# A change to a kernel

A Trainium2 kernel in raw Bass. Each change is traced through the code before it is run; then its result is given, and at the end why.

## The inputs

From the reference program:

~~~python
kernel_name = 'mk_xattn_ffn_d1_seqx_r4_ca4cc9'
~~~

The reference program's inputs, by name, type and shape:

~~~text
x: float32 [2, 512, 256]
ctx_1024: float32 [2, 1024, 256]
L0_xattn_W_Q: float32 [256, 256]
L0_xattn_b_Q: float32 [256]
L0_xattn_W_K: float32 [256, 256]
L0_xattn_b_K: float32 [256]
L0_xattn_W_V: float32 [256, 256]
L0_xattn_b_V: float32 [256]
L0_xattn_W_O: float32 [256, 256]
L0_xattn_b_O: float32 [256]
L0_ffn_router_w: float32 [8, 256]
L0_ffn_router_bias: float32 [8]
L0_ffn_sw1: float32 [256, 512]
L0_ffn_sw3: float32 [256, 512]
L0_ffn_sw2: float32 [512, 256]
L0_ffn_ew1: float32 [8, 256, 256]
L0_ffn_ew2: float32 [8, 256, 256]
~~~

## The kernel

This version passes the check below. Parts that the changes do not touch are left out, as marked.

~~~python
from contextlib import ExitStack
import concourse.bass as bass
from concourse import mybir
F32 = mybir.dt.float32
F32R = mybir.dt.float32r
BF16 = mybir.dt.bfloat16
ALU = mybir.AluOpType
ACT = mybir.ActivationFunctionType
AX = mybir.AxisListType
P = 128
B, S, T, D = 2, 512, 1024, 256
NH, DK = 16, 16
NE, HS = 8, 512
N = 512
KT = D // P
GH = 4
NG = B * NH // GH
HG = NH // GH
QT = S // P
KP = T // P // 2
UG = GH * KP
NU = NG * UG
LEAD = 20
TERMS = 6
KROWS = TERMS * DK
EPS = 1e-5
SLOTS = 3
# ... lines 28 to 34 stand in the diff
            ("K", 0, 1, 0), ("K", 0, 1, 1), ("Q", 0, 1, 0)] + [("V", 0, i, 0) for i in range(4)]
    jobs += [("T", 1, 0, 0), ("T", 1, 1, 0)]
# ... lines 37 to 39 left out
    NJ = len(jobs)
    kq_jobs = [j for j in jobs if j[0] in "KQ"]
    kq_of = {j: c for c, j in enumerate(kq_jobs)}
    def job_frees(i, upto):
        return sum(1 for n in range(upto) if n % 4 == i)
    def around_unit(n):
# ... lines 46 to 71 left out
        if n == 6 * UG + 8:
            todo += [("xpose2", 0)]
# ... lines 74 to 87 stand in the diff
            steps.append(("unit", n))
        steps += around_unit(n)
    pairs = [(tb, k) for tb in range(2) for k in range(4 + NE)]
    steps += [("h", 0), ("h", 1), ("sums", NG - 1), ("norm", NG - 1), ("h", 2), ("h", 3), ("oproj", 1)]
    for p in range(4, len(pairs)):
        tb, k = pairs[p]
# ... lines 94 to 100 left out
        elif k > 4:
            steps.append(("y", tb * (NE + 1) + k - 4))
# ... lines 103 to 115 stand in the diff
    def entry_of_pair(p):
        tb, k = pairs[p]
        return tb * (4 + 2 * NE) + (k if k < 4 else 4 + 2 * (k - 4))
    NSW = 6
# ... lines 120 to 122 left out
    EARLY = NSW + EW
# ... lines 124 to 128 left out
    with ExitStack() as ctx:
        def sb(name, shape, dt):
            return ctx.enter_context(nc.sbuf_tensor(name, shape, dt))
        def sem(name):
# ... lines 133 to 140 stand in the diff
        WH = sb("WH", [P, 10, N], F32R)
        XT = sb("XT", [P, 8, N], F32R)
        PB = sb("PB", [P, PR, 2 * N], F32)
        VA = sb("VA", [P, B, 8, NH, DK + 1], F32)
        QS = [sb(f"QS{i}", [P, GH, S], BF16) for i in range(SLOTS)]
        KS = [sb(f"KS{i}", [P, GH, T], BF16) for i in range(SLOTS)]
# ... lines 147 to 158 stand in the diff
        stats = sb("stats", [P, 8, 6], F32)
        mv = sb("mv", [P, 8, 2], F32)
        ve = sb("ve", [P, 8], F32)
        lnv = sb("lnv", [P, 8], F32)
        rstd0 = sb("rstd0", [P, 8], F32)
# ... lines 164 to 171 stand in the diff
        desc = sb("desc", [P, NE], F32)
        comb = sb("comb", [P, 8, NE], F32)
        sums16 = sb("sums16", [P, GH * N // P], F32)
        rsum16 = sb("rsum16", [P, GH * N // P], F32)
        xn = KS[2][:, :, :].bitcast(F32).rearrange("p a b -> p (a b)").rearrange("p (t d) -> p t d", d=D)
        craw = PB[:, 0:4, :].rearrange("p a b -> p (a b)").rearrange("p (k t) -> p k t", k=KT)
        wraw = PB[:, 4:6, :].rearrange("p a b -> p (a b)").rearrange("p (w k n) -> p w k n", w=4, k=KT)
        woraw = PB[:, 6, :].rearrange("p (g n) -> p g n", g=HG)
# ... lines 180 to 185 left out
        xt_hl = [XT[:, 4 * i:4 * i + 4, :].rearrange("p (k b) n -> p k b n", b=2) for i in range(2)]
# ... lines 187 to 194 left out
        ks_d = nc.dram_tensor("ks_d", (B, 2, 3, 2, DK, GH, T), BF16, kind="Internal").ap()
        ld_x = sem("ld_x")
# ... lines 197 to 204 stand in the diff
        acc_zero = sem("acc_zero")
        var_ready = sem("var_ready")
# ... lines 207 to 212 left out
        pool_split = sem("pool_split")
        pool_chain = sem("pool_chain")
        jobs_done = sem("jobs_done")
        job_free = [sem(f"job_free{i}") for i in range(4)]
        xt_hi = sem("xt_hi")
        kq_hi = sem("kq_hi")
        kq_mid = sem("kq_mid")
        kq_split = sem("kq_split")
        kq_stored = [sem(f"kq_stored{c}") for c in range(len(kq_jobs))]
        stk_loaded = [sem(f"stk_loaded{i}") for i in range(SLOTS)]
        bias_loaded = [sem(f"bias_loaded{i}") for i in range(2)]
        ring_full = sem("ring_full")
        ring_empty = sem("ring_empty")
        negm_ready = sem("negm_ready")
        scores_done = sem("scores_done")
        exp_done = sem("exp_done")
        pv_done = sem("pv_done")
        u_ready = sem("u_ready")
# ... lines 231 to 235 left out
        t2_hi = sem("t2_hi")
        rt_logits = sem("rt_logits")
        su_loaded = sem("su_loaded")
        su_recip = sem("su_recip")
        ru_loaded = sem("ru_loaded")
        ru_zero = sem("ru_zero")
        bvw_added = sem("bvw_added")
        rt_exp = sem("rt_exp")
        h_full = sem("h_full")
# ... lines 245 to 254 stand in the diff
        def _(sp):
            cT = ctxT.rearrange("(k p) t -> p k t", p=P)
            sp.dma_start(wraw[:, WK], wkT.rearrange("(k p) n -> p k n", p=P)).then_inc(ld_w[WK], 16)
            for tb in range(2):
                sp.dma_start(craw[:, :, tb * N:(tb + 1) * N], cT[:, :, tb * N:(tb + 1) * N]).then_inc(ld_ctx[tb], 16)
            sp.dma_start(x_sb[:, :, :], x.rearrange("(t p) d -> p t d", p=P)).then_inc(ld_x, 16)
            sp.dma_start(wraw[:, WQ], wqT.rearrange("(k p) n -> p k n", p=P)).then_inc(ld_w[WQ], 16)
            sp.dma_start(wraw[:, WV], wvT.rearrange("(k p) n -> p k n", p=P)).then_inc(ld_w[WV], 16)
            sp.dma_start(craw[:, :, T:], cT[:, :, T:]).then_inc(ld_ctx[2], 16)
            def load_stack(g):
                b, hg, s = g // HG, g % HG, g % SLOTS
                if hg % 2 == 0:
                    for c in range(kq_count(b, hg // 2), kq_count(b, hg // 2) + 3):
                        sp.wait_ge(kq_stored[c], 16)
# ... lines 269 to 275 stand in the diff
                    sp.dma_start(QS[s][rows, :, :].rearrange("r j t -> r (j t)"),
                                 qs_d[b, hg // 2, 3 - n:4 - n, hg % 2].rearrange("o d j t -> o d (j t)")
                                 .broadcast_to([n, DK, GH * S])).then_inc(stk_loaded[s], 16)
# ... lines 279 to 282 left out
            def load_bias(g):
                sp.wait_ge(ring_empty, ring_at[("negmax", g)] + 1)
                for c in range(2):
# ... lines 286 to 291 stand in the diff
                if c >= 4:
                    dst = dst.rearrange("p (k n) -> p k n", k=2)
                sp.dma_start(dst, chunk_src(c)).then_inc(wraw_loaded[c % 2], 16)
# ... lines 295 to 310 stand in the diff
                if g + SLOTS < NG:
                    load_stack(g + SLOTS)
                sp.wait_ge(u_ready, g + 1)
# ... lines 314 to 323 stand in the diff
        @block.gpsimd
        def _(pool):
            k = 0
# ... lines 327 to 334 stand in the diff
            pool.wait_ge(const_step, 3)
# ... lines 336 to 341 left out
            pool.wait_ge(consts, 1 + NE + 3)
# ... lines 343 to 358 stand in the diff
            pool.memset(KS[2][KROWS:KROWS + 2, :, :], 1.0).then_inc(ones2, 1)
            pool.wait_ge(ones2, 1)
            pool.wait_ge(xn_ready, 8)
            pool.wait_ge(bvw_added, 1)
            for t in range(8):
                pool.tensor_tensor(x_sb[:, t, :], x_sb[:, t, :], bo_sb[:, :], ALU.add).then_inc(bo_added, 1)
            def split_chunk(c):
                pool.wait_ge(wraw_loaded[c % 2], 16 * (c // 2 + 1))
                if c < NSW:
                    hi, lo = SWH[:, c, 0:N], SWH[:, c, N:]
                else:
                    s = (c - NSW) % EW
                    hi, lo = R1[:, s, 0:N], R1[:, s, N:]
                    if c == NSW:
# ... lines 373 to 385 stand in the diff
                split_chunk(c)
        @block.scalar
        def _(act):
            chain = [0]
            def link(ins):
# ... lines 391 to 407 stand in the diff
                act.activation(rstd0[:, :], lnv[:, :], ACT.Exp, scale=-0.5).then_inc(rstd_guess, 1)
            def split_high(i):
                it = splits[i]
                if it[0] == "w":
                    act.wait_ge(ld_w[it[1]], 16)
                    act.activation(w_hl[it[1]][0], wraw[:, it[1]], ACT.Copy).then_inc(split_hi, 1)
# ... lines 414 to 417 left out
            def job(n):
                kind, b, m, tb = jobs[n]
                if kind == "T":
                    act.wait_ge(jobs_done, n + 1)
                    act.activation(xt_hl[0][:, m, b, :], bank[n % 4][:, :], ACT.Copy).then_inc(xt_hi, 1)
                if kind == "V":
                    act.wait_ge(jobs_done, n + 1)
                    act.activation(VA[:, b, 2 * m:2 * m + 2, :, 0:DK],
                                   bank[n % 4].rearrange("p (t h d) -> p t h d", t=2, h=NH), ACT.Copy)\
                       .then_inc(job_free[n % 4], 1)
                if kind in "KQ":
# ... lines 429 to 452 stand in the diff
                if p == 0:
                    act.wait_ge(pv_done, 2 * (NU // 4 - 1))
# ... lines 455 to 461 left out
            for st in steps:
# ... lines 463 to 471 left out
                elif st[0] == "evac":
# ... lines 473 to 476 left out
                    else:
                        act.wait_ge(kq_split, len(kq_jobs))
                        act.wait_ge(acc_zero, 1)
                    act.activation(U, acc, ACT.Copy).then_inc(u_ready, 1)
                elif st[0] == "norm":
                    g = st[1]
                    act.wait_ge(ring_empty, ring_at[("sums", g)] + 1)
# ... lines 484 to 501 stand in the diff
                    act.activation(rt[:, 1, 4 * b:4 * b + 4], rt[:, 0, 4 * b:4 * b + 4], ACT.Exp, scale=-1.0)\
# ... lines 503 to 506 left out
        def _(dve):
            chain = [0]
            def link(ins):
# ... lines 510 to 516 stand in the diff
                link(last)
                for t in tiles:
                    last = dve.bn_aggr(mv[:, t, :], stats[:, t, :])
                link(last)
                dve.tensor_scalar(ve[:, :], mv[:, :, 1], EPS, None, ALU.add).then_inc(var_ready, 1)
# ... lines 522 to 540 left out
            def job(n):
                kind, b, m, tb = jobs[n]
                if kind == "T":
                    i = 2 * b + m
                    dve.wait_ge(xt_hi, i + 1)
                    dve.tensor_tensor(xt_hl[1][:, m, b, :], bank[n % 4][:, :], raw(xt_hl[0][:, m, b, :]), ALU.subtract)\
                        .then_inc(job_free[n % 4], 1)
                if kind in "KQ":
# ... lines 549 to 559 stand in the diff
                b = st[1]
                ts = slice(4 * b, 4 * b + 4)
                (lg, e_, s_, sel_, eq, w_, oh, oh2, both, prod) = (rt[:, i, ts] for i in range(10))
# ... lines 563 to 577 stand in the diff
                rbv = rb_sb[:, :].rearrange("p (o e) -> p o e", o=1)
# ... lines 579 to 602 left out
            def hidden(p):
                tb, k = pairs[p]
                for i in range(1 if k < 4 else 2):
# ... lines 606 to 609 left out
                    if k < 4:
# ... lines 611 to 648 stand in the diff
            def xt_low(i, b, src):
# ... lines 650 to 657 stand in the diff
                    dve.wait_ge(ld_x, 16)
# ... lines 659 to 663 left out
                        normalise(t)
# ... lines 665 to 697 stand in the diff
                elif st[0] == "recip":
# ... lines 699 to 701 left out
                    dve.reciprocal(rsum16[:, :], sums16[:, :]).then_inc(su_recip, 1)
# ... lines 703 to 714 stand in the diff
                    add_y(st[1])
        @block.tensor
        def _(pe):
# ... lines 718 to 721 left out
            def job(n):
                kind, b, m, tb = jobs[n]
                o = bank[n % 4]
# ... lines 725 to 732 stand in the diff
                elif kind == "T":
# ... lines 734 to 751 left out
                else:
                    pe.wait_ge(split_lo, 5 if b == 0 else 7)
                    for t in range(2):
                        c0 = b * T + (2 * m + t) * P
                        for kt in range(KT):
# ... lines 757 to 770 stand in the diff
                elif st[0] == "unit":
# ... lines 772 to 775 left out
                    if r == 0:
                        pe.wait_ge(bias_loaded[g % 2], 32 * (g // 2 + 1))
# ... lines 778 to 811 stand in the diff
                                         nhl[:, g % 2, qt].rearrange("p c j -> p (c j)"), identb[:, :],
                                         start=True, stop=True)
                    last.then_inc(ring_full, 1)
                elif st[0] == "pv":
# ... lines 816 to 822 stand in the diff
                            else:
                                pe.wait_ge(acc_zero, 1)
                    b, hg = g // HG, g % HG
                    for j in range(GH):
                        last = pe.matmul(acc[32 * j:32 * j + DK + 1, :], VA[:, b, 2 * kp + kk, GH * hg + j, :],
                                         PB[:, (4 * q + j) % PR, kk * N:(kk + 1) * N],
                                         start=(kp == 0 and kk == 0), stop=(kp == KP - 1 and kk == 1))
# ... lines 830 to 885 stand in the diff
                        else:
# ... lines 887 to 898 left out
                    r.then_inc(h_full, 1)
# ... lines 900 to 912 stand in the diff
                            else:
                                w, c0 = R1[:, (2 * (tb * NE + k - 1) + 1) % EW, :], i * D
# ... lines 915 to 921 stand in the diff
    return sum(1 for i in range(p + 1) if i % 2 == p % 2 and pairs[i][1] < 4)
_OUTS = [((1024, 256), 'float32')]
def kernel(**inputs):
# ... lines 925 to 928 left out
    nc = _bacc.Bacc("TRN2", target_bir_lowering=False, num_devices=1)
# ... lines 930 to 943 stand in the diff
    arrays, args = {}, []
    for name, v in data.items():
        v = _np.ascontiguousarray(v)
        arrays[f"in_{name}_dram"] = v
        args.append(nc.dram_tensor(f"in_{name}_dram", v.shape, _mybir.dt.from_np(v.dtype), kind="ExternalInput").ap())
    args.append(nc.dram_tensor("out_0_dram", (B * S, D), F32, kind="ExternalOutput").ap())
# ... lines 950 to 952 left out
~~~

## The check

Each version is built for the chip and then run in the instruction-level simulator with its race detector on. The run must end, and the outputs must be finite and agree with the reference within bounds. A version can fail by a data race, a semaphore race, a deadlock, NaN or inf, wrong values, a read of memory that it has not written, or a refusal by the build. The simulator fills memory that was never written with NaN and refuses most reads of bytes that still belong to an earlier tile. The race detector takes semaphore waits and drains, with what follows from them, as order. Queue order serves between TensorE's matmuls and transposes, except in the row-tile case below; on another engine it does not order a compute instruction's write after an earlier compute instruction's read, whatever the distance. It also counts as data races, when nothing orders them, two engines on one PSUM bank and 32-partition quadrant, reads included; two matmuls from different row tiles of one tiling mode into one bank and quadrant; and two Pool instructions in which different Q7 cores both read or both write the same 16 partitions, the cores being counted from each operand's start partition. A wait on an engine's compute instruction covers its earlier compute instructions. Most reads of SBUF or PSUM bytes last written under another tensor's name are refused, padding included.

## Change 1, to the kernel above

~~~diff
--- before.py
+++ after.py
@@ -28,7 +28,7 @@
 PR = 8
 HR = 7
 EW = 6
-def xattn_ffn(nc, x, ctxT, bqkT, wqT, wkT, wvT, bvT, woT, bo, rwT, rbias, sw1, sw3, sw2, ew1, ew2, out):
+def xattn_ffn(nc, x, ctxT, wqT, wkT, wvT, woP, smalls, bias_rows, sw1, sw3, sw2, ew1, ew2, out):
     splits = [("w", 0), ("c", 0, 0), ("c", 0, 1), ("w", 1), ("w", 2), ("c", 1, 0), ("c", 1, 1)]
     NSP = len(splits)
     jobs = [("K", 0, 0, 0), ("K", 0, 0, 1), ("T", 0, 0, 0), ("T", 0, 1, 0), ("Q", 0, 0, 0),
@@ -74,14 +74,19 @@
         if n == 6 * UG + 13:
             todo += [("router", 0)]
         return todo
-    steps = [("split", i) for i in range(3)] + [("stats", 0), ("split", 3), ("job", 0), ("job", 1), ("norm1", 0)]
-    steps += [("job", 2), ("job", 3), ("job", 4), ("split", 4), ("job", 5), ("norm1", 1), ("split", 5), ("split", 6)]
+    steps = [("split", i) for i in range(3)] + [("stats", 0), ("job", 0), ("job", 1), ("mid", 0), ("norm1", 0)]
+    steps += [("split", 3), ("mid", 1), ("job", 2), ("job", 3), ("mid", 2), ("mid", 3), ("job", 4), ("split", 4)]
+    steps += [("job", 5), ("mid", 4), ("norm1", 1), ("job", 6), ("mid", 5), ("split", 5), ("job", 7), ("mid", 6)]
+    steps += [("split", 6), ("mid", 7)]
     m = 0
-    for n in range(6, NJ):
+    for n in range(8, NJ):
         steps.append(("job", n))
-        if n >= 11:
-            for m in range(2 * (n - 11), min(2 * (n - 11) + 2, UG)):
-                steps.append(("max", m))
+        if m < UG and n >= 9:
+            steps.append(("max", m))
+            m += 1
+        if n > 8:
+            steps.append(("mid", n - 1))
+    steps += [("mid", NJ - 1), ("clear",)] + [("max", i) for i in range(m, UG)]
     steps += [("negmax", 0)] + [("max", m) for m in range(UG, LEAD)]
     for n in range(NU + 6):
         if n < NU:
@@ -103,13 +108,10 @@
         elif k == 0:
             steps.append(("y", tb * (NE + 1) - 1))
     steps.append(("y", 2 * (NE + 1) - 1))
-    ring_at, NR, turn_at = {}, 0, {}
+    ring_at = {}
     for st in steps:
-        if st[0] in ("max", "negmax", "sums", "oproj") or st in (("xpose2", 0), ("router", 0)):
-            ring_at[st] = NR
-            NR += 2 if st[0] in ("max", "oproj", "xpose2") else 1
-        elif st[0] in ("y", "xpose2", "router"):
-            turn_at[st] = len(turn_at)
+        if st[0] in ("max", "negmax", "sums", "oproj", "xpose2", "router", "y"):
+            ring_at[st] = len(ring_at)
     def y_of_entry(i):
         tb, k = i // (4 + 2 * NE), i % (4 + 2 * NE)
         return tb * (NE + 1) + (0 if k < 4 else 1 + (k - 4) // 2)
@@ -133,8 +135,7 @@
             return ctx.enter_context(nc.semaphore(name))
         psum = ctx.enter_context(nc.psum_tensor("psum", [P, 8, N], F32))
         bank = [psum[:, i, :] for i in range(8)]
-        ring = bank[4:7]
-        acc = bank[7]
+        acc = bank[3]
         x_sb = sb("x_sb", [P, 8, D], F32)
         R1 = sb("R1", [P, 8, 1024], F32R)
         SWH = sb("SWH", [P, NSW, 1024], F32R)
@@ -147,12 +148,14 @@
         RAW = sb("RAW", [P, 2, N], F32)
         TMP = sb("TMP", [P, 4, N], F32)
         PARTS = sb("PARTS", [P, 2, 3, N], BF16)
-        bv_sb = sb("bv_sb", [P, HG], F32)
-        bo_sb = sb("bo_sb", [P, D], F32)
-        bqk = sb("bqk", [P, 4], F32)
-        rw_raw = sb("rw_raw", [P, KT, NE], F32)
+        parts = [PARTS[:, 0], PARTS[:, 1],
+                 RAW[:, :, :].bitcast(BF16).rearrange("p a b -> p (a b)")[:, 0:3 * N].rearrange("p (i n) -> p i n", i=3)]
+        small = sb("small", [P, 4 + HG + KT * NE], F32)
+        bqk, bv_sb = small[:, 0:4], small[:, 4:4 + HG]
+        rw_raw = small[:, 4 + HG:].rearrange("p (k e) -> p k e", k=KT)
+        rows = sb("rows", [P, D + NE], F32)
+        bo_sb, rb_sb = rows[:, 0:D], rows[:, D:]
         rw = sb("rw", [P, 2, KT, NE], F32R)
-        rb_sb = sb("rb_sb", [P, NE], F32)
         ident = sb("ident", [P, P], F32)
         identb = sb("identb", [P, P], BF16)
         sel = sb("sel", [P, P], F32)
@@ -164,8 +167,7 @@
         nt1 = sb("nt1", [P, 8], F32)
         nt2 = sb("nt2", [P, 8], F32)
         rstd = sb("rstd", [P, 8], F32)
-        mx = sb("mx", [P, 2, GH, QT, 2], F32)
-        negm = sb("negm", [P, GH, QT], F32)
+        negm = sb("negm", [P, 2, GH, QT], F32)
         nhl = sb("nhl", [P, 2, QT, 2, GH], BF16)
         one8 = sb("one8", [P, 4 * NE], F32)
         rs = sb("rs", [P, 8, 8], F32)
@@ -197,8 +199,8 @@
         ld_ctx = [sem(f"ld_ctx{i}") for i in range(3)]
         ld_w = [sem(f"ld_w{w}") for w in range(3)]
         ld_wo = sem("ld_wo")
-        ld_bias = sem("ld_bias")
-        ld_rw = sem("ld_rw")
+        ld_small = sem("ld_small")
+        ld_rows = sem("ld_rows")
         consts = sem("consts")
         const_step = sem("const_step")
         ones2 = sem("ones2")
@@ -245,10 +247,10 @@
         h_free = [sem(f"h_free{i}") for i in range(2)]
         g_ready = sem("g_ready")
         ht_ready = sem("ht_ready")
-        turn_full = sem("turn_full")
-        turn_free = sem("turn_free")
         stored = sem("stored")
         block = ctx.enter_context(nc.Block())
+        def ring_bank(st, i=0):
+            return bank[4 + 2 * (ring_at[st] % 2) + i]
         def kq_count(b, m):
             return 3 * (2 * b + m)
         @block.sync
@@ -269,7 +271,7 @@
                 if g == 2:
                     sp.wait_ge(jobs_done, jobs.index(("T", 1, 1, 0)) + 1)
                 if g >= SLOTS:
-                    sp.wait_ge(scores_done, UG * (g - SLOTS + 1))
+                    sp.wait_ge(scores_done, 2 * UG * (g - SLOTS + 1))
                 row = 0
                 for n in (3, 2, 1):
                     rows = slice(row, row + n * DK)
@@ -286,6 +288,8 @@
                     sp.dma_start(QS[g % SLOTS][KROWS + c:KROWS + c + 1, :, :],
                                  nrow[GH * c:GH * c + GH, g % 2, :]).then_inc(bias_loaded[g % 2], 16)
             def load_chunk(c):
+                if c == 0:
+                    sp.wait_ge(kq_stored[11], 16)
                 if c >= 2:
                     sp.wait_ge(w_split, c - 1)
                 dst = RAW[:, c % 2, :]
@@ -295,16 +299,15 @@
             for c, (kind, b, m, tb) in enumerate(kq_jobs):
                 sp.wait_ge(kq_split, c + 1)
                 dst = qs_d[b, m] if kind == "Q" else ks_d[b, m, :, :, :, :, tb * N:(tb + 1) * N]
-                sp.dma_start(dst.rearrange("p l d j t -> (l d j) p t"), PARTS[:, c % 2, :, :])\
+                sp.dma_start(dst.rearrange("p l d j t -> (l d j) p t"), parts[c % 3])\
                     .then_inc(kq_stored[c], 16)
                 if c == 2:
                     load_stack(0)
+                if c == 4:
                     load_stack(1)
-                if c == 5:
+                if c == 8:
                     load_stack(2)
             load_bias(0)
-            for c in range(EARLY):
-                load_chunk(c)
             for g in range(NG):
                 if g + 1 < NG:
                     load_bias(g + 1)
@@ -314,10 +317,12 @@
                 sp.dma_start(sums16[:, :], U[DK::32, :]).then_inc(su_loaded, 16)
                 sp.wait_ge(su_recip, g + 1)
                 sp.dma_start(RU[DK::32, :], rsum16[:, :]).then_inc(ru_loaded, 16)
+                for c in range(2 * g, min(2 * g + 2, EARLY)):
+                    load_chunk(c)
             for c in range(EARLY, NCH):
                 load_chunk(c)
             for tb in range(2):
-                sp.wait_ge(turn_free, turn_at[("y", (tb + 1) * (NE + 1) - 1)] + 1)
+                sp.wait_ge(ring_empty, ring_at[("y", (tb + 1) * (NE + 1) - 1)] + 1)
                 sp.dma_start(out.rearrange("(t p) d -> p t d", p=P)[:, 4 * tb:4 * tb + 4, :],
                              x_sb[:, 4 * tb:4 * tb + 4, :]).then_inc(stored, 16)
             sp.wait_ge(stored, 32)
@@ -327,8 +332,6 @@
             for t in (ident, identb, sel):
                 pool.memset(t[:, :], 0.0).then_inc(const_step, 1)
             pool.memset(RU, 0.0).then_inc(ru_zero, 1)
-            pool.memset(bv_sb[:, :], 0.0).then_inc(ru_zero, 1)
-            pool.memset(woraw, 0.0).then_inc(const_step, 1)
             pool.memset(VA[:, :, :, :, DK:DK + 1], 1.0).then_inc(consts, 1)
             for e in range(NE):
                 pool.memset(desc[:, e:e + 1], float(NE - e)).then_inc(consts, 1)
@@ -343,16 +346,16 @@
             for s in range(2):
                 pool.memset(KS[s][KROWS:KROWS + 2, :, :], 1.0).then_inc(consts, 1)
                 pool.wait_ge(consts, 1 + NE + 3 + s + 1)
-            pool.wait_ge(ld_rw, 32)
-            pool.tensor_scalar(rw[:, 0], rw_raw[:, :, :], 1.0, 1.0, ALU.mult, ALU.mult).then_inc(pool_chain, 1)
-            pool.wait_ge(ld_wo, 16 * GH)
+            pool.wait_ge(ld_small, 16)
+            pool.tensor_scalar(rw[:, 0], rw_raw, 1.0, 1.0, ALU.mult, ALU.mult).then_inc(pool_chain, 1)
+            pool.wait_ge(ld_wo, 16)
             pool.tensor_scalar(wo_hl[0], woraw, 1.0, 1.0, ALU.mult, ALU.mult).then_inc(pool_chain, 1)
             pool.wait_ge(pool_chain, 2)
-            pool.tensor_tensor(rw[:, 1], rw_raw[:, :, :], raw(rw[:, 0]), ALU.subtract).then_inc(pool_split, 1)
+            pool.tensor_tensor(rw[:, 1], rw_raw, raw(rw[:, 0]), ALU.subtract).then_inc(pool_split, 1)
             pool.tensor_tensor(wo_hl[1], woraw, raw(wo_hl[0]), ALU.subtract).then_inc(pool_split, 1)
             for c in range(len(kq_jobs)):
                 pool.wait_ge(kq_mid, c + 1)
-                pool.tensor_tensor(PARTS[:, c % 2, 2, :], TMP[:, c % 2, :], PARTS[:, c % 2, 1, :], ALU.subtract)\
+                pool.tensor_tensor(parts[c % 3][:, 2, :], TMP[:, c % 3, :], parts[c % 3][:, 1, :], ALU.subtract)\
                     .then_inc(kq_split, 1)
             pool.wait_ge(jobs_done, jobs.index(("T", 1, 1, 0)) + 1)
             pool.wait_ge(kq_split, len(kq_jobs))
@@ -373,13 +376,13 @@
                         pool.wait_ge(jobs_done, NJ)
                     if c >= EARLY:
                         q = (c - EARLY) // 2
-                        pool.wait_ge(turn_full, turn_at[("y", q // NE * (NE + 1) + 1 + q % NE)] + 1)
+                        pool.wait_ge(ring_full, ring_at[("y", q // NE * (NE + 1) + 1 + q % NE)] + 1)
                 pool.tensor_scalar(hi, RAW[:, c % 2, :], 1.0, 1.0, ALU.mult, ALU.mult).then_inc(pool_chain, 1)
                 pool.wait_ge(pool_chain, 3 + c)
                 pool.tensor_tensor(lo, RAW[:, c % 2, :], raw(hi), ALU.subtract).then_inc(w_split, 1)
-            for c in range(EARLY):
-                split_chunk(c)
             for g in range(NG):
+                for c in range(2 * g, min(2 * g + 2, EARLY)):
+                    split_chunk(c)
                 pool.wait_ge(a_hi, g + 1)
                 pool.tensor_tensor(ao[g % HG][1], RC, raw(ao[g % HG][0]), ALU.subtract).then_inc(a_lo, 1)
             for c in range(EARLY, NCH):
@@ -391,17 +394,10 @@
                 chain[0] += 1
                 ins.then_inc(act_chain, 1)
                 act.wait_ge(act_chain, chain[0])
-            act.dma_start(bqk[:, :], bqkT).then_inc(ld_bias, 16)
-            act.dma_start(bo_sb[:, :], bo.rearrange("(a n) -> a n", a=1).broadcast_to([P, D])).then_inc(ld_bias, 16)
-            act.dma_start(rw_raw[:, :, :], rwT.rearrange("(k p) n -> p k n", p=P)).then_inc(ld_rw, 16)
-            act.dma_start(rb_sb[:, :], rbias.rearrange("(a n) -> a n", a=1).broadcast_to([P, NE])).then_inc(ld_rw, 16)
-            act.wait_ge(const_step, 4)
-            for j in range(GH):
-                act.dma_start(woraw[32 * j:32 * j + DK, :, :],
-                              woT.rearrange("(g j d) n -> j d g n", g=HG, j=GH)[j]).then_inc(ld_wo, 16)
-            act.wait_ge(ru_zero, 2)
-            for j in range(GH):
-                act.dma_start(bv_sb[32 * j:32 * j + DK, :], bvT[:, j, :]).then_inc(ld_bias, 16)
+            act.dma_start(small[:, :], smalls).then_inc(ld_small, 16)
+            act.dma_start(woraw, woP).then_inc(ld_wo, 16)
+            act.dma_start(rows[:, :], bias_rows.rearrange("(a n) -> a n", a=1).broadcast_to([P, D + NE]))\
+               .then_inc(ld_rows, 16)
             def first_rstd(n):
                 act.wait_ge(var_ready, n)
                 link(act.activation(lnv[:, :], ve[:, :], ACT.Ln))
@@ -429,24 +425,24 @@
                     c = kq_of[jobs[n]]
                     act.wait_ge(jobs_done, n + 1)
                     if c == 0:
-                        act.wait_ge(ld_bias, 16 * (2 + GH))
-                    if c >= 2:
-                        act.wait_ge(kq_split, c - 1)
-                        act.wait_ge(kq_stored[c - 2], 16)
+                        act.wait_ge(ld_small, 16)
+                    if c >= 3:
+                        act.wait_ge(kq_split, c - 2)
+                        act.wait_ge(kq_stored[c - 3], 16)
                     bias = bqk[:, m:m + 1] if kind == "Q" else bqk[:, 2 + m:3 + m]
-                    act.activation(TMP[:, c % 2, :], bank[n % 4][:, :], ACT.Identity, bias=bias).then_inc(kq_hi, 1)
-                    act.activation(PARTS[:, c % 2, 0, :], bank[n % 4][:, :], ACT.Identity, bias=bias)\
+                    act.activation(TMP[:, c % 3, :], bank[n % 4][:, :], ACT.Identity, bias=bias).then_inc(kq_hi, 1)
+                    act.activation(parts[c % 3][:, 0, :], bank[n % 4][:, :], ACT.Identity, bias=bias)\
                         .then_inc(job_free[n % 4], 1)
             def unit(n):
-                act.wait_ge(scores_done, n + 1)
                 if n >= PR:
                     act.wait_ge(pv_done, 2 * (n // 4) - 2)
                 elif n == 0:
                     act.wait_ge(pool_split, 2)
                     act.wait_ge(split_lo, NSP)
-                e = 2 * (n % 2)
-                act.activation(PB[:, n % PR, :], psum[:, e:e + 2, :].rearrange("p a b -> p (a b)"), ACT.Exp,
-                               scale=DK ** -0.5).then_inc(exp_done, 1)
+                for i in range(2):
+                    act.wait_ge(scores_done, 2 * n + i + 1)
+                    act.activation(PB[:, n % PR, i * N:(i + 1) * N], bank[(2 * n + i) % 3], ACT.Exp,
+                                   scale=DK ** -0.5).then_inc(exp_done, 1)
             def hidden(p):
                 tb, k = pairs[p]
                 act.wait_ge(h_full, p + 1)
@@ -484,18 +480,13 @@
                     if g == 0:
                         act.wait_ge(jobs_done, NJ)
                     if g == HG:
-                        act.wait_ge(ring_full, ring_at[("oproj", 0)] + 2)
+                        act.wait_ge(ring_full, ring_at[("oproj", 0)] + 1)
                     act.activation(ao[g % HG][0], RC, ACT.Copy).then_inc(a_hi, 1)
                 elif st[0] == "xpose2":
                     b = st[1]
+                    act.wait_ge(ring_full, ring_at[st] + 1)
                     for i in range(2):
-                        if b == 0:
-                            act.wait_ge(ring_full, ring_at[st] + i + 1)
-                            src = ring[(ring_at[st] + i) % 3]
-                        else:
-                            act.wait_ge(turn_full, turn_at[st] + 1)
-                            src = bank[4 + 2 * (turn_at[st] % 2) + i]
-                        act.activation(xt_hl[0][:, i, b, :], src, ACT.Copy).then_inc(t2_hi, 1)
+                        act.activation(xt_hl[0][:, i, b, :], ring_bank(st, i), ACT.Copy).then_inc(t2_hi, 1)
                 elif st[0] == "router":
                     b = st[1]
                     act.wait_ge(rt_logits, b + 1)
@@ -510,7 +501,6 @@
                 chain[0] += 1
                 ins.then_inc(dve_chain, 1)
                 dve.wait_ge(dve_chain, chain[0])
-            dve.memset(acc[:, :], 0.0).then_inc(acc_zero, 1)
             def layer_stats(n, tiles):
                 for t in tiles:
                     last = dve.bn_stats(stats[:, t, :], x_sb[:, t, :])
@@ -549,11 +539,11 @@
                     c = kq_of[jobs[n]]
                     dve.wait_ge(kq_hi, c + 1)
                     dve.wait_ge(job_free[n % 4], n // 4 + 1)
-                    link(dve.tensor_tensor(TMP[:, c % 2, :], TMP[:, c % 2, :], PARTS[:, c % 2, 0, :], ALU.subtract))
-                    dve.tensor_copy(PARTS[:, c % 2, 1, :], TMP[:, c % 2, :]).then_inc(kq_mid, 1)
+                    link(dve.tensor_tensor(TMP[:, c % 3, :], TMP[:, c % 3, :], parts[c % 3][:, 0, :], ALU.subtract))
+                    dve.tensor_copy(parts[c % 3][:, 1, :], TMP[:, c % 3, :]).then_inc(kq_mid, 1)
                 if kind == "B":
                     dve.wait_ge(jobs_done, n + 1)
-                    dve.wait_ge(ld_bias, 16 * (2 + GH))
+                    dve.wait_ge(ld_rows, 16)
                     dve.tensor_tensor(bo_sb[:, :], bank[n % 4][:, 0:D], bo_sb[:, :], ALU.add)\
                        .then_inc(bvw_added, 1)
             def route(st):
@@ -563,15 +553,13 @@
                 dst = comb[:, ts, :]
                 if b == 0:
                     dve.wait_ge(consts, 14)
-                    dve.wait_ge(ld_rw, 32)
-                    src = ring_wait(st)
-                else:
-                    dve.wait_ge(turn_full, turn_at[st] + 1)
-                    src = bank[4 + 2 * (turn_at[st] % 2)]
+                    dve.wait_ge(ld_rows, 16)
+                ring_wait(st)
+                src = ring_bank(st)
                 ins = dve.tensor_copy(lg, src[:, 0:4 * NE].rearrange("p (t e) -> p t e", e=NE))
                 ins.then_inc(rt_logits, 1)
                 dve.wait_ge(rt_logits, b + 1)
-                dve.tensor_copy(rs[:, 0, 0:1], lg[:, 0, 0:1]).then_inc(ring_empty if b == 0 else turn_free, 1)
+                dve.tensor_copy(rs[:, 0, 0:1], lg[:, 0, 0:1]).then_inc(ring_empty, 1)
                 dve.wait_ge(rt_exp, b + 1)
                 bc = lambda v: v.broadcast_to([P, 4, NE])
                 col = lambda i: rs[:, i, ts].rearrange("p (t o) -> p t o", o=1)
@@ -611,38 +599,36 @@
                         dve.tensor_tensor(gt, gt, bank[2 * (p % 2) + 1], ALU.mult).then_inc(h_free[p % 2], 1)
                         dve.wait_ge(h_free[p % 2], shared_before(pairs, p))
                     if e >= HR:
-                        dve.wait_ge(turn_full, turn_at[("y", y_of_entry(e - HR))] + 1)
+                        dve.wait_ge(ring_full, ring_at[("y", y_of_entry(e - HR))] + 1)
                     elif e == 2:
-                        dve.wait_ge(ring_full, ring_at[("oproj", 1)] + 2)
+                        dve.wait_ge(ring_full, ring_at[("oproj", 1)] + 1)
                     link(dve.tensor_copy(hi, gt))
                     dve.tensor_tensor(lo, gt, raw(hi), ALU.subtract).then_inc(ht_ready, 1)
             def add_y(y):
                 tb, k = y // (NE + 1), y % (NE + 1)
-                turn = turn_at[("y", y)]
-                dve.wait_ge(turn_full, turn + 1)
+                ring_wait(("y", y))
                 for t in range(4):
-                    src = bank[4 + 2 * (turn % 2) + t // 2][:, (t % 2) * D:(t % 2 + 1) * D]
+                    src = ring_bank(("y", y), t // 2)[:, (t % 2) * D:(t % 2 + 1) * D]
                     dst = x_sb[:, 4 * tb + t, :]
                     if k == 0:
                         last = dve.tensor_tensor(dst, src, dst, ALU.add)
                     else:
                         last = dve.scalar_tensor_tensor(out=dst, in0=src, scalar=comb[:, 4 * tb + t, k - 1:k],
                                                         in1=dst, op0=ALU.mult, op1=ALU.add)
-                last.then_inc(turn_free, 1)
-                dve.wait_ge(turn_free, turn + 1)
-            def ring_wait(st, i=0):
-                dve.wait_ge(ring_full, ring_at[st] + i + 1)
-                return ring[(ring_at[st] + i) % 3]
+                last.then_inc(ring_empty, 1)
+                dve.wait_ge(ring_empty, ring_at[("y", y)] + 1)
+            def ring_wait(st):
+                dve.wait_ge(ring_full, ring_at[st] + 1)
             def maxima(m):
                 g, r = m // UG, m % UG
-                for half in range(2):
-                    src = ring_wait(("max", m), half)
-                    dve.tensor_reduce(mx[:, g % 2, r // QT, r % QT, half:half + 1], src[:, :], AX.X, ALU.max)\
-                        .then_inc(ring_empty, 1)
+                ring_wait(("max", m))
+                k0 = 4 + 2 * (ring_at[("max", m)] % 2)
+                dve.tensor_reduce(negm[:, g % 2, r // QT, r % QT:r % QT + 1],
+                                  psum[:, k0:k0 + 2, :].rearrange("p a n -> p (a n)"), AX.X, ALU.max, negate=True)\
+                   .then_inc(ring_empty, 1)
                 if r == UG - 1:
-                    dve.wait_ge(ring_empty, ring_at[("max", m)] + 2)
-                    link(dve.tensor_reduce(negm[:, :, :], mx[:, g % 2], AX.X, ALU.max, negate=True))
-                    nv = negm[:, :, :].rearrange("p j q -> p q j")
+                    dve.wait_ge(ring_empty, ring_at[("max", m)] + 1)
+                    nv = negm[:, g % 2].rearrange("p j q -> p q j")
                     link(dve.tensor_copy(nhl[:, g % 2, :, 0, :], nv))
                     dve.tensor_tensor(nhl[:, g % 2, :, 1, :], nv, nhl[:, g % 2, :, 0, :], ALU.subtract)\
                        .then_inc(negm_ready, 1)
@@ -650,8 +636,11 @@
                 dve.wait_ge(t2_hi, 2 * b + i + 1)
                 return dve.tensor_tensor(xt_hl[1][:, i, b, :], src, raw(xt_hl[0][:, i, b, :]), ALU.subtract)
             for st in steps:
-                if st[0] == "job":
+                if st[0] == "mid":
                     job(st[1])
+                elif st[0] == "clear":
+                    dve.wait_ge(job_free[3], job_frees(3, NJ))
+                    dve.memset(acc, 0.0).then_inc(acc_zero, 1)
                 elif st[0] == "split":
                     split_low(st[1])
                 elif st[0] == "stats":
@@ -665,33 +654,34 @@
                 elif st[0] == "ln2":
                     b = st[1]
                     if b == 0:
-                        dve.wait_ge(scores_done, 6 * UG)
-                    dve.wait_ge(ring_empty, ring_at[("oproj", b)] + 2)
+                        dve.wait_ge(scores_done, 2 * 6 * UG)
+                    dve.wait_ge(ring_empty, ring_at[("oproj", b)] + 1)
                     layer_stats(2 + b, range(4 * b, 4 * b + 4))
                     refine_rstd(2 + b)
                     for t in range(4 * b, 4 * b + 4):
                         normalise(t)
                 elif st[0] == "xpose2":
                     b = st[1]
-                    if b == 0:
-                        for i in range(2):
-                            xt_low(i, b, ring_wait(st, i)).then_inc(ring_empty, 1)
-                    else:
-                        xt_low(0, b, bank[4 + 2 * (turn_at[st] % 2)])
-                        xt_low(1, b, bank[5 + 2 * (turn_at[st] % 2)]).then_inc(turn_free, 1)
+                    ring_wait(st)
+                    xt_low(0, b, ring_bank(st, 0))
+                    xt_low(1, b, ring_bank(st, 1)).then_inc(ring_empty, 1)
                 elif st[0] == "router":
                     route(st)
                 elif st[0] == "max":
                     maxima(st[1])
                 elif st[0] == "negmax":
                     g = st[1]
-                    src = ring_wait(st)
+                    ring_wait(st)
+                    src = ring_bank(st)
+                    if g == 0:
+                        dve.wait_ge(kq_split, len(kq_jobs))
                     if g >= 2:
                         dve.wait_ge(bias_loaded[g % 2], 32 * (g // 2))
                     dve.tensor_copy(nrow[:, g % 2, :], src[0:2 * GH, :]).then_inc(ring_empty, 1)
                 elif st[0] == "sums":
                     g = st[1]
-                    src = ring_wait(st)
+                    ring_wait(st)
+                    src = ring_bank(st)
                     if g:
                         dve.wait_ge(a_lo, g)
                     dve.tensor_tensor(RC, src[:, :], U, ALU.mult).then_inc(ring_empty, 1)
@@ -703,12 +693,12 @@
                 elif st[0] == "oproj":
                     b = st[1]
                     dve.wait_ge(bo_added, 8)
+                    ring_wait(st)
                     for i in range(2):
-                        src = ring_wait(st, i)
                         t = 4 * b + 2 * i
                         dst = x_sb[:, t:t + 2, :]
-                        dve.tensor_tensor(dst, src[:, :].rearrange("p (t n) -> p t n", t=2), dst, ALU.add)\
-                           .then_inc(ring_empty, 1)
+                        last = dve.tensor_tensor(dst, ring_bank(st, i).rearrange("p (t n) -> p t n", t=2), dst, ALU.add)
+                    last.then_inc(ring_empty, 1)
                 elif st[0] == "h":
                     hidden(st[1])
                 elif st[0] == "y":
@@ -725,8 +715,8 @@
                 if n >= 4:
                     pe.wait_ge(job_free[n % 4], n // 4)
                 if kind == "B":
-                    pe.wait_ge(ld_bias, 16 * (2 + GH))
-                    pe.wait_ge(ld_wo, 16 * GH)
+                    pe.wait_ge(ld_small, 16)
+                    pe.wait_ge(ld_wo, 16)
                     for hg in range(HG):
                         r = pe.matmul(o[:, 0:D], bv_sb[:, hg:hg + 1].broadcast_to([P, P]), woraw[:, hg, :],
                                       start=(hg == 0), stop=(hg == HG - 1))
@@ -757,14 +747,9 @@
                             r = product(o[:, t * D:(t + 1) * D], [c[:, kt, c0:c0 + P] for c in ctx_hl],
                                         [w[:, kt, :] for w in w_hl[WV]], kt == 0, kt == KT - 1)
                 r.then_inc(jobs_done, 1)
-            def ring_wait(st, i=0):
-                at = ring_at[st] + i
-                if at >= 3:
-                    pe.wait_ge(ring_empty, at - 2)
-                return ring[at % 3]
-            def turn_wait(st):
-                if turn_at[st] >= 2:
-                    pe.wait_ge(turn_free, turn_at[st] - 1)
+            def ring_wait(st):
+                if ring_at[st] >= 2:
+                    pe.wait_ge(ring_empty, ring_at[st] - 1)
             for st in steps:
                 if st[0] == "job":
                     job(st[1])
@@ -778,34 +763,30 @@
                         if g == 2:
                             pe.wait_ge(ones2, 1)
                         pe.wait_ge(stk_loaded[s], 96 * (g // SLOTS + 1))
-                    if n < 2:
-                        for i in range(2):
-                            bk = 2 * n + i
-                            last_job = NJ - 1 - (NJ - 1 - bk) % 4
-                            if jobs[last_job][0] == "B":
-                                pe.wait_ge(bvw_added, 1)
-                            pe.wait_ge(job_free[bk], job_frees(bk, NJ) - (jobs[last_job][0] == "B"))
-                    else:
-                        pe.wait_ge(exp_done, n - 1)
                     for i in range(2):
+                        t = 2 * n + i
+                        if t < 3:
+                            pe.wait_ge(job_free[t], job_frees(t, NJ))
+                        else:
+                            pe.wait_ge(exp_done, t - 2)
                         k0 = (2 * kp + i) * P
-                        last = pe.matmul(bank[2 * (n % 2) + i][:, :], KS[s][0:KROWS + 2, j, k0:k0 + P],
-                                         QS[s][0:KROWS + 2, j, :], start=True, stop=True)
-                    last.then_inc(scores_done, 1)
+                        pe.matmul(bank[t % 3], KS[s][0:KROWS + 2, j, k0:k0 + P], QS[s][0:KROWS + 2, j, :],
+                                  start=True, stop=True).then_inc(scores_done, 1)
                 elif st[0] == "max":
                     m = st[1]
                     g, r = m // UG, m % UG
                     s, j, qt = g % SLOTS, r // QT, r % QT
                     if r == 0:
                         pe.wait_ge(stk_loaded[s], 96 * (g // SLOTS + 1))
+                    ring_wait(st)
                     for half in range(2):
-                        o = ring_wait(st, half)
-                        pe.matmul(o[:, :], QS[s][0:KROWS, j, qt * P:(qt + 1) * P],
-                                  KS[s][0:KROWS, j, half * N:(half + 1) * N], start=True, stop=True)\
-                          .then_inc(ring_full, 1)
+                        last = pe.matmul(ring_bank(st, half), QS[s][0:KROWS, j, qt * P:(qt + 1) * P],
+                                         KS[s][0:KROWS, j, half * N:(half + 1) * N], start=True, stop=True)
+                    last.then_inc(ring_full, 1)
                 elif st[0] == "negmax":
                     g = st[1]
-                    o = ring_wait(st)
+                    ring_wait(st)
+                    o = ring_bank(st)
                     pe.wait_ge(negm_ready, g + 1)
                     for qt in range(QT):
                         last = pe.matmul(o[0:2 * GH, qt * P:(qt + 1) * P],
@@ -816,7 +797,7 @@
                     q, kk = st[1:]
                     g, kp = q // KP, q % KP
                     if kk == 0:
-                        pe.wait_ge(exp_done, 4 * q + 4)
+                        pe.wait_ge(exp_done, 2 * (4 * q + 4))
                         if kp == 0:
                             if g:
                                 pe.wait_ge(u_ready, g)
@@ -830,56 +811,52 @@
                     last.then_inc(pv_done, 1)
                 elif st[0] == "sums":
                     g = st[1]
-                    o = ring_wait(st)
+                    ring_wait(st)
+                    o = ring_bank(st)
                     pe.wait_ge(ru_loaded, 16 * (g + 1))
                     pe.matmul(o[:, :], sel[:, :], RU, start=True, stop=True).then_inc(ring_full, 1)
                 elif st[0] == "oproj":
                     b = st[1]
                     pe.wait_ge(a_lo, HG * (b + 1))
                     pe.wait_ge(pool_split, 2)
+                    ring_wait(st)
                     for i in range(2):
-                        o = ring_wait(st, i)
+                        o = ring_bank(st, i)
                         for t in range(2):
                             t0 = (2 * i + t) * P
                             for hg in range(HG):
                                 last = product(o[:, t * D:(t + 1) * D], [a[:, t0:t0 + P] for a in ao[hg]],
                                                [w[:, hg, :] for w in wo_hl], hg == 0, hg == HG - 1)
-                        last.then_inc(ring_full, 1)
+                    last.then_inc(ring_full, 1)
                 elif st[0] == "xpose2":
                     b = st[1]
                     pe.wait_ge(xn_ready, 8 + 4 * b + 4)
-                    if b:
-                        turn_wait(st)
+                    ring_wait(st)
                     for i in range(2):
-                        o = bank[4 + 2 * (turn_at[st] % 2) + i] if b else ring_wait(st, i)
                         for t in range(4):
-                            r = pe.transpose(o[:, t * P:(t + 1) * P], xn[:, 4 * b + t, i * P:(i + 1) * P], ident[:, :])
-                        if b == 0:
-                            r.then_inc(ring_full, 1)
-                    if b:
-                        r.then_inc(turn_full, 1)
+                            r = pe.transpose(ring_bank(st, i)[:, t * P:(t + 1) * P],
+                                             xn[:, 4 * b + t, i * P:(i + 1) * P], ident[:, :])
+                    r.then_inc(ring_full, 1)
                 elif st[0] == "router":
                     b = st[1]
-                    if b:
-                        pe.wait_ge(turn_free, turn_at[("xpose2", 1)] + 1)
-                        turn_wait(st)
-                        o = bank[4 + 2 * (turn_at[st] % 2)]
-                    else:
-                        pe.wait_ge(ring_empty, ring_at[("xpose2", 0)] + 2)
-                        o = ring_wait(st)
+                    pe.wait_ge(ring_empty, ring_at[("xpose2", b)] + 1)
+                    ring_wait(st)
+                    o = ring_bank(st)
                     for t in range(4):
                         for kt in range(KT):
                             r = product(o[:, t * NE:(t + 1) * NE], [v[:, kt, b, t * P:(t + 1) * P] for v in xt_hl],
                                         [rw[:, u, kt, :] for u in range(2)], kt == 0, kt == KT - 1)
-                    r.then_inc(turn_full if b else ring_full, 1)
+                    r.then_inc(ring_full, 1)
                 elif st[0] == "h":
                     p = st[1]
                     tb, k = pairs[p]
                     if p == 0:
-                        pe.wait_ge(exp_done, NU)
+                        pe.wait_ge(exp_done, 2 * NU)
                         pe.wait_ge(w_split, NSW)
+                    if p == 1:
+                        pe.wait_ge(u_ready, NG)
                     if tb and k == 0:
-                        pe.wait_ge(turn_free, turn_at[("xpose2", 1)] + 1)
+                        pe.wait_ge(ring_empty, ring_at[("xpose2", 1)] + 1)
                     if p >= 2:
                         if pairs[p - 2][1] < 4:
                             pe.wait_ge(h_free[p % 2], shared_before(pairs, p - 2))
@@ -900,13 +877,11 @@
                 elif st[0] == "y":
                     y = st[1]
                     tb, k = y // (NE + 1), y % (NE + 1)
-                    if y == 0:
-                        pe.wait_ge(ring_empty, NR)
-                    turn_wait(st)
+                    ring_wait(st)
                     ents = [tb * (4 + 2 * NE) + i for i in (range(4) if k == 0 else (2 + 2 * k, 3 + 2 * k))]
                     pe.wait_ge(ht_ready, ents[-1] + 1)
                     for t in range(4):
-                        o = bank[4 + 2 * (turn_at[st] % 2) + t // 2][:, (t % 2) * D:(t % 2 + 1) * D]
+                        o = ring_bank(st, t // 2)[:, (t % 2) * D:(t % 2 + 1) * D]
                         for i, e in enumerate(ents):
                             if k == 0:
                                 w, c0 = SWH[:, 4 + i // 2, :], (i % 2) * D
@@ -915,7 +890,7 @@
                             r = product(o, [h[:, t * P:(t + 1) * P] for h in hid[e % HR]],
                                         [w[:, u * N + c0:u * N + c0 + D] for u in range(2)],
                                         i == 0, i == len(ents) - 1)
-                    r.then_inc(turn_full, 1)
+                    r.then_inc(ring_full, 1)
 def raw(ap):
     return ap.bitcast(F32)
 def shared_before(pairs, p):
@@ -930,14 +905,21 @@
     a = {k: _np.asarray(v) for k, v in inputs.items()}
     def by_d(v):
         return v.reshape(-1, HG, GH, DK).transpose(0, 1, 3, 2).reshape(v.shape)
+    def padded(v):
+        rows = v.reshape(HG, GH, DK, -1).transpose(1, 2, 0, 3)
+        out = _np.zeros((GH, 32, HG, v.shape[-1]), v.dtype)
+        out[:, :DK] = rows
+        return out.reshape(P, HG, -1)
     data = {
         "x": a["x"].reshape(B * S, D),
         "ctxT": a["ctx_1024"].reshape(B * T, D).T,
-        "bqkT": _np.stack([by_d(a["L0_xattn_b_Q"]), by_d(a["L0_xattn_b_K"])]).reshape(2 * KT, P).T,
-        "wqT": by_d(a["L0_xattn_W_Q"].T), "wkT": by_d(a["L0_xattn_W_K"].T),
-        "wvT": a["L0_xattn_W_V"].T, "bvT": a["L0_xattn_b_V"].reshape(HG, GH, DK).transpose(2, 1, 0),
-        "woT": a["L0_xattn_W_O"].T, "bo": a["L0_xattn_b_O"],
-        "rwT": a["L0_ffn_router_w"].T, "rbias": a["L0_ffn_router_bias"],
+        "wqT": by_d(a["L0_xattn_W_Q"].T), "wkT": by_d(a["L0_xattn_W_K"].T), "wvT": a["L0_xattn_W_V"].T,
+        "woP": padded(a["L0_xattn_W_O"].T),
+        "smalls": _np.concatenate([
+            by_d(a["L0_xattn_b_Q"]).reshape(KT, P).T, by_d(a["L0_xattn_b_K"]).reshape(KT, P).T,
+            padded(a["L0_xattn_b_V"][:, None])[:, :, 0],
+            a["L0_ffn_router_w"].T.reshape(KT, P, NE).transpose(1, 0, 2).reshape(P, KT * NE)], axis=1),
+        "bias_rows": _np.concatenate([a["L0_xattn_b_O"], a["L0_ffn_router_bias"]]),
         "sw1": a["L0_ffn_sw1"], "sw3": a["L0_ffn_sw3"], "sw2": a["L0_ffn_sw2"],
         "ew1": a["L0_ffn_ew1"], "ew2": a["L0_ffn_ew2"],
     }
~~~

### Trace

**1. Hunks in order.**
- Signature: `woP`, `smalls` and `bias_rows` replace six inputs.
- Steps: DVE's half of a job moves to `("mid", n)`, and `("clear",)` is new. Maxima start at job 9.
- `ring_at` becomes one counter of two-bank turns. `turn_at`, `NR`, `turn_full` and `turn_free` go.
- PSUM: `acc = bank[3]`. `ring_bank` gives banks 4/5 or 6/7. Scores use banks 0 to 2.
- SBUF: `parts` has three slots, the third in RAW. `small` and `rows` are packed. `mx` goes, and `negm` gets two halves.
- SP: stack and chunk loads are re-timed, and `scores_done` counts double.
- Pool: two memsets go, slots become c % 3, and chunks are split inside the group loop.
- ACT: three input DMAs; slots become c % 3; an exponential covers one bank.
- DVE: `clear`, one reduce over two banks, and `ring_wait` everywhere.
- PE: job B's waits change. Unit waits are per bank: `job_free[t]` for t < 3, else `exp_done`. The waits of xpose2, router, h and y that were on `turn_free` move to the ring; those of max and oproj become one per two-bank turn.
- Host: `padded` and the concatenations.

**2. Packed inputs.** `smalls` has 2 + 2 + 4 + 16 = 24 columns, and `small` has 4 + HG + KT * NE = 24. `woP` is [128, 4, 256], and `woraw` is PB[:, 6] viewed as (4, 256). The host zeros fill rows 16 to 31 of each 32, so the removed memsets leave no unwritten byte. `rows` is 256 + 8 wide, equal to the concatenated vector. In `load_stack` the name `rows` is a local slice and does not disturb the tensor. Shapes agree.

**3. Who waits for those DMAs?** Pool waits `ld_small` 16 and `ld_wo` 16. PE's job B waits both. ACT waits `ld_small` at c = 0. DVE waits `ld_rows` 16 before adding into `bo_sb` and before the router. `ru_zero` now reaches 1. Its printed wait for 2 is removed; any other wait on it lies in lines left out.

**4. Three slots of TMP and parts.** Is slot 0 reused too early at c = 3? ACT waits `kq_split` ≥ 1 and `kq_stored[0]` ≥ 16. Pool's split of c = 0 follows `kq_mid`, which follows DVE's reads, so Pool and DVE have finished with the slot and the store has landed. At c = 11 the wait is `kq_split` ≥ 9 and `kq_stored[8]`. Slot 2 lies in RAW: the last store from it is c = 11, and `load_chunk(0)` waits `kq_stored[11]`. The third slot is 3 * 512 of 2048 bf16 elements, so it is in bounds. Closed.

**5. Start order of the stacks.** SP stores c = 0, 1, 2, then loads stack 0, whose jobs are 0, 1 and 4. `("max", 0)` is traced after job 9. PE needs stack 0 there, and DVE's mids up to 7 precede max 0, so c = 2 was completed. `load_stack(1)` has hg = 1 and needs no new store. `load_stack(2)` after c = 8 waits `kq_stored[3..5]` and for the T job at index 13, earlier than the job of c = 8. No cycle here.

**6. Ring turns.** Turn 0 takes banks 4/5, turn 1 takes 6/7, and turn 2 waits `ring_empty` ≥ 1. Each max, negmax, sums, oproj, xpose2, router and y increments `ring_full` once on PE and `ring_empty` once on DVE. `tensor_reduce` reads 1024 fp32 across two adjacent banks after both matmuls, since `ring_full` hangs on the second one. The order of turns is the same list on both engines.

**7. Scores over three banks.** Unit 1, i = 0, has t = 2 and needs the last job of bank 2 freed. At i = 1, t = 3 goes to bank 0 and waits `exp_done` ≥ 1, the exponential of t = 0. A middle trip, t = 101, waits 99, the exponential of t = 98 on the same bank. ACT waits `scores_done` ≥ t + 1. Steady state holds. That leaves t = 0, 1 and 2.

**8. Do the first-use counts of `job_free` get reached?** The new wait is `pe.wait_ge(job_free[t], job_frees(t, NJ))`. `job_frees` is `sum(1 for n in range(upto) if n % 4 == i)`, one per job of any kind. The removed code read `job_frees(bk, NJ) - (jobs[last_job][0] == "B")`, with a separate wait on `bvw_added`. Who increments `job_free`?
- K and Q: ACT's second activation, once.
- V: ACT's activation, once.
- T: DVE's subtract, once.
- B: DVE's add into `bo_sb` ends in `.then_inc(bvw_added, 1)` only. ACT's `job` has no branch for B, and PE adds only to `jobs_done`.

So the bank of job B gets one increment fewer than `job_frees` returns.

**9. Is there a B job, and where?** The lines that append it (37 to 39) are left out, but Pool waits `bvw_added` ≥ 1, which only a B job gives, so the passing code has one. A later job on B's bank would wait `job_free[n % 4]` ≥ n // 4, which counts B, and the passing code would have hung. Hence B is the last job of its bank. The other jobs are twelve K/Q, four T and eight V, if batch 1 mirrors batch 0. With B that makes 25; at n = 24 B would use bank 0, with 7 jobs (0, 4, ..., 24) and 6 frees.

**10. Consequence for each possible bank.**
- B on bank 0, 1 or 2: PE, in unit 0 or 1, waits for example `job_free[0]` ≥ 7 while the semaphore stops at 6. Nothing later increments it. ACT then waits on `scores_done`, and DVE, Pool and SP stop behind them.
- B on bank 3: DVE at `clear` executes `dve.wait_ge(job_free[3], job_frees(3, NJ))` and never passes. The remaining maxima stall, and PE with them.

Either way the kernel stops on every schedule.

**11. Could something fail before that point?** A bank conflict in the prologue: jobs stay on banks 0 to 3, maxima on 4 to 7. In a T job DVE reads only after `xt_hi`, so ACT's read is over. A K or Q bank is read by ACT alone. The clear of `acc` follows all frees of bank 3. `nrow` is written after `kq_split` reaches 12. No unordered pair appears among the printed lines, and no new operand breaks an engine rule: Pool touches only SBUF, and DVE has at most one PSUM tensor input.

**12. Weighing.** One certain fault stands: the correction for job B was dropped from the count, while B still signals only `bvw_added`. The forecast is a wait that is never met, at the first units or at `clear`. What remains uncertain is the position of B in the unseen lines, which step 9 bounds from both sides.

Verdict before the run: it deadlocks (chance of passing: 4 in 100).

### Result

The version deadlocked.

~~~text
DeadlockException: Deadlock detected!
simulate(): machine quiescent with 76 timeline(s) still parked — deadlock:
  core 0 I-112: parked on SemWait { wait: SyncWait { sync_type: semaphore, id: 150, ant_name: Some("ring_empty"), wait_mode: sem_ge_imm, wait_value: Some(36), wait_reg: None }, receive_overhead_ns: 0 }
  core 0 I-1627: parked on SemWait { wait: SyncWait { sync_type: semaphore, id: 149, ant_name: Some("ring_full"), wait_mode: sem_ge_imm, wait_value: Some(22), wait_reg: None }, receive_overhead_ns: 7 }
  core 0 I-2753: parked on SemWait { wait: SyncWait { sync_type: semaphore, id: 124, ant_name: Some("job_free0"), wait_mode: sem_ge_imm, wait_value: Some(7), wait_reg: None }, receive_overhead_ns: 29 }
[cut]
~~~

## Trying a fix

Steps 8 to 10 found this fault. The `job_free0` >= 7 line is PE's wait for t = 0 in unit 0: `job_frees` counts B, which signals only `bvw_added`, so six frees arrive. DVE's `ring_full` >= 22 follows the 21 leading turns. `ring_empty` >= 36 is likely SP's. The list is cut.

~~~diff
--- before.py
+++ after.py
@@ -41,4 +41,6 @@
     kq_jobs = [j for j in jobs if j[0] in "KQ"]
     kq_of = {j: c for c, j in enumerate(kq_jobs)}
+    def bank_frees(i):
+        return sum(1 for n in range(i, NJ, 4) if jobs[n][0] != "B")
     def job_frees(i, upto):
         return sum(1 for n in range(upto) if n % 4 == i)
@@ -640,5 +642,6 @@
                     job(st[1])
                 elif st[0] == "clear":
-                    dve.wait_ge(job_free[3], job_frees(3, NJ))
+                    dve.wait_ge(bvw_added, 1)
+                    dve.wait_ge(job_free[3], bank_frees(3))
                     dve.memset(acc, 0.0).then_inc(acc_zero, 1)
                 elif st[0] == "split":
@@ -767,5 +770,6 @@
                         t = 2 * n + i
                         if t < 3:
-                            pe.wait_ge(job_free[t], job_frees(t, NJ))
+                            pe.wait_ge(bvw_added, 1)
+                            pe.wait_ge(job_free[t], bank_frees(t))
                         else:
                             pe.wait_ge(exp_done, t - 2)
~~~

Six frees meet the new count on bank 0, and `bvw_added` orders PE's first score after DVE's read of job B. Every `mid` precedes `clear`, so the extra wait there closes no cycle; bank 3's count is unchanged when B lies elsewhere. The remaining risk is a fault after unit 0 that the stop hid: the unseen `pv` placement, the tighter three-bank rotation or a left-out line still using an old count. The printed ring and slot counts agree, so a pass is more likely. Chance of passing: 77 in 100.

The patched version passed the check.

The run bears out the count: the waits of unit 0 are now met. The wait at `clear` was met before the patch too, since DVE had gone past it to `ring_full` >= 22. The patched version was not run on a chip. The patch cures the fault and gives up no part of the change. The `bvw_added` wait before `clear` is more order than needed unless B uses bank 3. Letting B's add signal `job_free[n % 4]` was another place. The try's `ring_empty` reading partly rests on left-out lines.

## Why change 1 failed

A `wait_ge` is met only when the increments of the semaphore add up to at least its value; the code's counts decide this. Before the change the correction `(jobs[last_job][0] == "B")` kept the awaited value reachable, and a separate wait held PE until DVE had read B's bank. The Trainium skill's page on hangs lists unsatisfiable semaphore waits as a cause, so a chip would hang too.

The trace in hindsight. The forecast was right, and by the real cause. Step 8 decided it, by listing who increments `job_free` for each kind of job. Step 9 rested on left-out lines: 25 jobs with B at n = 24 on bank 0 was inferred on the condition "if batch 1 mirrors batch 0"; the awaited 7 on `job_free0` agrees with it but does not by itself show that B is the last job. The message also settles step 10 for its first branch, PE in unit 0, rather than DVE at `clear`. Step 3 left other waits on `ru_zero` open; the patched version passed with that semaphore's increments unchanged, so none stops it.

To carry over. When a change replaces a wait whose count carried a correction, list which instruction increments the semaphore for each kind of job, and compare that sum with the new count, the odd kind included.
